# A change to a kernel

A Trainium2 kernel in raw Bass. Each change is traced through the code before it is run; then its result is given, and at the end why.

## The inputs

From the reference program:

~~~python
kernel_name = 'mk_adj_ffn_d1_adj_r2_adc160'
_drawn_inputs = setup_inputs
def setup_inputs(seed: int=0):
    np.random.seed(seed)
    _w = jnp.asarray
    def _rec_inputs():
        import jax
        import jax.numpy as jnp
        _gk = jax.random.key(seed)
        x = -0.0005207 + 1.001 * jax.random.normal(jax.random.fold_in(_gk, 1), (2048, 256), jnp.float32)
        _a = jax.random.bernoulli(jax.random.fold_in(_gk, 2), 0.00390625, (2048, 2048))
        adj = _a.astype(jnp.int32)
        return (x, adj)
    x, adj = _rec_inputs()
    def _L0_gnn_setup():
        import jax, jax.numpy as jnp
        import numpy as np
        HEAD_SIZE = 8
        QK_DIM = 256
        V_DIM = 256
        N = 2048
        ATT_DIM = QK_DIM // HEAD_SIZE
        SCALE = ATT_DIM ** (-0.5)
        NEG_FILL = jnp.float32(-9000000000000000.0)
        key = jax.random.key(seed)
        k1, k2, k3, k4 = jax.random.split(key, 4)
        x1 = jax.random.normal(k1, (N, QK_DIM), dtype=jnp.float32)
        x2 = jax.random.normal(k2, (N, QK_DIM), dtype=jnp.float32)
        v = jax.random.normal(k3, (N, V_DIM), dtype=jnp.float32)
        adj = jax.random.randint(k4, (N, N), 0, 2, dtype=jnp.int32)
        return {'x1': x1, 'x2': x2, 'v': v, 'adj': adj}
    _L0_gnn_all = _L0_gnn_setup()
    _L0_gnn_in = {k: v for k, v in _L0_gnn_all.items() if k in ('x2', 'v')}
    del _L0_gnn_all
    def _L0_ffn_setup():
        import jax, jax.numpy as jnp
        import numpy as np
        TOP_K = 2
        key = jax.random.key(seed)
        ks = jax.random.split(key, 7)
        B, S, D = (4, 2048, 256)
        E, H = (16, 4 * 256)
        s_in = 1.0 / np.sqrt(D)
        s_h = 1.0 / np.sqrt(H)
        return {'x': jax.random.normal(ks[0], (B, S, D), dtype=jnp.float32), 'Wg': jax.random.normal(ks[1], (D, E), dtype=jnp.float32) * s_in, 'bg': jnp.zeros((E,), dtype=jnp.float32), 'W1': jax.random.normal(ks[2], (E, D, H), dtype=jnp.float32) * s_in, 'b1': jnp.zeros((E, H), dtype=jnp.float32), 'W2': jax.random.normal(ks[3], (E, H, D), dtype=jnp.float32) * s_h, 'b2': jnp.zeros((E, D), dtype=jnp.float32)}
    _L0_ffn_all = _L0_ffn_setup()
    _L0_ffn_in = {k: v for k, v in _L0_ffn_all.items() if k in ('Wg', 'bg', 'W1', 'b1', 'W2', 'b2')}
    del _L0_ffn_all
    return {'x': x, 'adj': adj, 'L0_gnn_x2': _L0_gnn_in['x2'], 'L0_gnn_v': _L0_gnn_in['v'], 'L0_ffn_Wg': _L0_ffn_in['Wg'], 'L0_ffn_bg': _L0_ffn_in['bg'], 'L0_ffn_W1': _L0_ffn_in['W1'], 'L0_ffn_b1': _L0_ffn_in['b1'], 'L0_ffn_W2': _L0_ffn_in['W2'], 'L0_ffn_b2': _L0_ffn_in['b2']}
def setup_inputs(seed=0):
    import zlib
    import numpy as np
    out = dict(_drawn_inputs(seed))
    spreads = {'L0_ffn_bg': (0.0, 0.1), 'L0_ffn_b1': (0.0, 0.1), 'L0_ffn_b2': (0.0, 0.1)}
    factors = {}
    for name, (base, spread) in spreads.items():
        noise = np.random.default_rng([zlib.crc32(name.encode()), seed]).standard_normal(out[name].shape)
        drawn = base * np.exp(spread * noise) if base else spread * noise
        out[name] = jnp.asarray(drawn.astype(out[name].dtype))
    for name, factor in factors.items():
        out[name] = (out[name] * factor).astype(out[name].dtype)
    return out
~~~

## The kernel

This version passes the check below. Parts that the changes do not touch are left out, as marked.

~~~python
import math
from collections import namedtuple
from contextlib import ExitStack
import concourse.bass as bass
from concourse import mybir
F32, F32R, BF16, I32, U32 = mybir.dt.float32, mybir.dt.float32r, mybir.dt.bfloat16, mybir.dt.int32, mybir.dt.uint32
ALU = mybir.AluOpType
ACT = mybir.ActivationFunctionType
AX = mybir.AxisListType
Shared = namedtuple("Shared", "place banks ident ones ahead scattered t_done s_done pv_done x1_out")
KEYS_AT, SCORES_AT, PROBS_AT, VALUES_AT, ARENA = 0, 65536, 98304, 163840, 180224
Programs = namedtuple("Programs", "sync gpsimd scalar vector tensor")
def attention_stage(nc, ctx, shared, experts, x, adj, x2, v, wg, bg, x1, slots_x, first_rows, region):
    ident, ones, ahead, scattered = shared.ident, shared.ones, shared.ahead, shared.scattered
    t_done, s_done, pv_done, x1_out = shared.t_done, shared.s_done, shared.pv_done, shared.x1_out
    E = wg.shape[1]
    TOPK = 2
    N, D = x.shape
    H = 8
    DH = D // H
    P = 128
    NT = N // P
    KS = 3 * DH
    HALF = N // 2
    BANK = 512
    GRP = N // BANK
    BPG = BANK // P
    BATCH = 4
    SM = 4
    SCALE = DH ** -0.5
    MASKED = 9000000000000000.0
    EPS = 1e-5
    x_t = x.rearrange("(t p) d -> t p d", p=P)
# ... lines 34 to 39 left out
    DC = D // P
    REGION = region
    WIDTH = slots_x.shape[1]
    ID, WT = D, D + 1
    def sb(name, shape, dt):
        return ctx.enter_context(nc.sbuf_tensor(name, shape, dt))
    def sem(name):
        return ctx.enter_context(nc.semaphore(name))
    keysT = shared.place("keysT", [KS, H, N], F32R, KEYS_AT)
    scores = shared.place("scores", [P, SM, N], F32, SCORES_AT)
    probsT = shared.place("probsT", [P, H, NT, P], F32, PROBS_AT)
# ... lines 51 to 57 stand in the diff
    x_res = sb("x_res", [P, D], F32)
    att = sb("att", [P, D], F32)
# ... lines 60 to 65 left out
    nscale = sb("nscale", [P, NT], F32)
    stats = x1_sb[:, 0:6 * NT].rearrange("p (t c) -> p t c", c=6)
    veps, rstd, newton = (x1_sb[:, (6 + i) * NT:(7 + i) * NT] for i in range(3))
    wg_sb = sb("wg_sb", [P, DC, E], F32)
    bg_bc = sb("bg_bc", [P, E], F32)
    before = sb("before", [P, P], BF16)
    iota_e = sb("iota_e", [P, E], F32)
    y_mid = sb("y_mid", [P, D], F32)
    y_row = sb("y_row", [P, TOPK, WIDTH], F32)
    pad_id = sb("pad_id", [P, 1], F32)
    row_id = sb("row_id", [P, 1], F32)
# ... lines 77 to 83 stand in the diff
    y_veps, y_rstd, y_newton = (y_small[:, i:i + 1] for i in range(3))
    y_bits = sb("y_bits", [P, 1], I32)
# ... lines 86 to 88 left out
    top_at = sb("top_at", [P, TOPK], F32)
    pos = xn[:, TOPK * E:TOPK * E + E]
    at12 = xn[:, 0:TOPK * E].rearrange("p (k e) -> p k e", e=E)
# ... lines 92 to 97 left out
    x2_all = scores[:, 0:2, :].rearrange("p a n -> p (a n)").rearrange("p (t d) -> p t d", d=D)
    k_nat = [scores[:, 2 + i // 2, i % 2 * HALF:i % 2 * HALF + H * KS].rearrange("p (h c d) -> p h c d", c=3, d=DH)
             .bitcast(F32R) for i in range(4)]
    s_ps, t_ps, (o_ps, a_ps) = shared.banks[0:2], shared.banks[2:4], shared.banks[4:6]
    x_in, v_in, pads_ready, padded = sem("x_in"), sem("v_in"), sem("pads_ready"), sem("padded")
    pad_step, ids_ready = sem("pad_step"), sem("ids_ready")
    x2_in = [sem(f"x2_in{i}") for i in range(4)]
    ident_zero, ident_ready = sem("ident_zero"), sem("ident_ready")
    k_hi, k_split, k_tr, k_dve, k_act = sem("k_hi"), sem("k_split"), sem("k_tr"), sem("k_dve"), sem("k_act")
    ln_step, ln_ready = sem("ln_step"), sem("ln_ready")
# ... lines 108 to 114 stand in the diff
    den_ready, att_ready, x1_ready = sem("den_ready"), sem("att_ready"), sem("x1_ready")
    wg_in, stats_step, stats_ready = sem("wg_in"), sem("stats_step"), sem("stats_ready")
    route_step, pool_waited, row_normed = sem("route_step"), sem("pool_waited"), sem("row_normed")
    yT_done, yT_ev, lg_done, lg_ready = sem("yT_done"), sem("yT_ev"), sem("lg_done"), sem("lg_ready")
    picked, ranked, ranks_ready, slots_found = sem("picked"), sem("ranked"), sem("ranks_ready"), sem("slots_found")
    lg_step, centred = sem("lg_step"), sem("centred")
    diff_ready, ediff_ready, wt_step, wt_ready = sem("diff_ready"), sem("ediff_ready"), sem("wt_step"), sem("wt_ready")
# ... lines 122 to 127 stand in the diff
    WT_SUM, POS, AHEAD, WT_FIRST, CHOSEN, WT_SECOND, SLOTS = 21, 22, 23, 24, 26, 27, 28
    def routed(r, what):
        return SLOTS * (r - FAST) + what
    last_small = sb("last_small", [P, 2, 4], F32)
    last_of = sb("last_of", [P, 2, TOPK], U32)
    last_pos = sb("last_pos", [P, E], F32)
    last_chosen = sb("last_chosen", [P, TOPK, E], F32)
# ... lines 135 to 141 stand in the diff
    def copied(groups, it, h, g=GRP - 1):
        return (it * H + h) * len(groups) + sum(1 for i in groups if i <= g)
    FIRST, MID, LAST, DRAIN = range(4)
    def back(phase, it, h, d):
        if phase == FIRST and h < d or phase == DRAIN and h >= d:
            return None
        return (it, h - d) if h >= d else (it - 1, h - d + H)
    def wait(eng, s, value):
        if not isinstance(value, int) or value > 0:
            eng.wait_ge(s, value)
    def tiles(step):
        step(FIRST, 0, 0)
        for it in range(1, NT - 1):
            step(MID, it, it % 2)
        step(LAST, NT - 1, 1)
    def to_route(it):
        return None if isinstance(it, int) and it < 2 else it - 2
# ... lines 159 to 169 left out
    def sync(sp):
        sp.dma_start(x2_all[:, 0:4, :], x2_p[:, 0:4, :]).then_inc(x2_in[0], 16)
        sp.dma_start(x_q[:, :], x_t[0]).then_inc(xq_in, 16)
        for i in range(1, 4):
            sp.dma_start(x2_all[:, 4 * i:4 * i + 4, :], x2_p[:, 4 * i:4 * i + 4, :]).then_inc(x2_in[i], 16)
# ... lines 175 to 177 left out
        experts.load_biases(sp)
        sp.dma_start(bg_bc[:, :], bg.rearrange("(a e) -> a e", a=1).to_broadcast([P, E])).then_inc(wg_in, 16)
        def pad_regions():
            sp.wait_ge(pads_ready, 1)
            for e in range(E):
                row = e * REGION
                whole = first_rows // P * P
                sp.dma_start(slots_x[row:row + whole, :].rearrange("(c p) w -> p c w", p=P),
# ... lines 186 to 192 stand in the diff
                wait(sp, x1_ready, it - 1)
# ... lines 194 to 199 stand in the diff
        sp.dma_start(x_res[:, :], x_t[NT - 1]).then_inc(xr_in, 16)
        sp.wait_ge(t_done, GRP * (H * NT - 2))
        sp.wait_ge(s_done, 2 * H * NT)
        experts.load_weights(sp, 0)
        sp.wait_ge(t_done, GRP * H * NT)
        experts.load_weights(sp, 1)
        sp.wait_ge(x1_ready, NT)
        sp.dma_start(x1_t[NT - 1], x1_sb[:, :]).then_inc(x1_out, 16)
    def gpsimd(pool):
        pool.dma_start(masks[0][:, :], adj_t[0]).then_inc(adj_in, 16)
        nc.gpsimd.memset(ident[:, :], 0.0).then_inc(ident_zero, 1)
# ... lines 211 to 213 left out
        pool.wait_ge(ident_zero, 1)
        nc.gpsimd.affine_select(out=ident[:, :], in_=ident[:, :], compare_op=ALU.not_equal, fill=1.0, base=0,
# ... lines 216 to 246 stand in the diff
        nc.gpsimd.memset(y_row[:, :, WT + 1:WIDTH], 0.0)
        nc.gpsimd.iota(row_id[:, :], pattern=[[0, 1]], base=0, channel_multiplier=1, allow_small_or_imprecise_dtypes=True)
# ... lines 249 to 257 left out
        def chain(r, first):
            n = [2 + first]
            def do(ins):
# ... lines 261 to 263 left out
                pool.sem_inc(pool_waited, 1)
# ... lines 265 to 290 left out
        def scatter(r):
            do = chain(r, NORM + PICK)
            pool.wait_ge(ranks_ready, r + 1)
            pool.sem_inc(pool_waited, 1)
# ... lines 295 to 300 left out
            pool.sem_inc(slots_found, 1)
# ... lines 302 to 304 left out
            pool.sem_inc(pool_waited, 1)
            for k in range(TOPK):
                pool.indirect_dma_start(out=slots_x[:, :], out_offset=bass.IndirectOffsetOnAxis(ap=slot_of[:, k:k + 1], axis=0),
                                        in_=y_row[:, k, :], in_offset=None).then_inc(scattered, 16)
        def tile(phase, it, odd):
            r = to_route(it)
# ... lines 311 to 320 stand in the diff
                wait(pool, x1_out, 16 * (it - 1))
# ... lines 322 to 327 stand in the diff
            pool.wait_ge(last_step, routed(r, RSTD))
            if i == 0:
                pool.wait_ge(scattered, 16 * TOPK * r)
            else:
                pool.wait_ge(pads_zero, 1)
            pool.sem_inc(pool_waited, 1)
            row_at = row_id if i == 0 else last_row_id
            nc.gpsimd.tensor_copy(rows[:, :, ID:ID + 1].bitcast(I32), row_at[:, :].unsqueeze(1).to_broadcast([P, TOPK, 1])
                                  ).then_inc(ids_ready, 1)
            tt(rows[:, 0, 0:D], last_mid[i][:, :], rstd_at.to_broadcast([P, D]), ALU.mult)
            tt(rows[:, 1, 0:D], last_mid[i][:, :], rstd_at.to_broadcast([P, D]), ALU.mult).then_inc(row_normed, 1)
        def last_scatter(r):
            i = r - FAST
# ... lines 341 to 343 left out
            pool.sem_inc(pool_waited, 1)
            for k in range(TOPK):
# ... lines 346 to 352 stand in the diff
        last_rows_of(NT - 2)
        last_scatter(NT - 2)
        experts.clear_rows(pool)
        last_rows_of(NT - 1)
        last_scatter(NT - 1)
# ... lines 358 to 374 stand in the diff
            act.wait_ge(x2_in[q], 16)
            for t in keys_of(q):
                key_high(t)
                if t - 2 in ACT_KEYS:
# ... lines 379 to 391 stand in the diff
                if two is not None and not (phase == FIRST and h == 2):
                    copy_group(*two, 0)
                    copy_group(*two, 1)
                prev = back(phase, it, h, 1)
                if prev is not None:
# ... lines 397 to 399 left out
                    nc.scalar.activation(buf, buf, ACT.Exp, bias=row_min[:, 1, g % 4:g % 4 + 1], scale=-1.0,
                                         accum_out=row_sum[:, bass.ds(t * H + g, 1)]).then_inc(exp_done, 1)
                if phase == FIRST and h == 1:
                    copy_group(it, 0, 0)
                    copy_group(it, 0, 1)
                if h == 6 and to_route(it) is not None:
                    weigh(to_route(it))
# ... lines 407 to 419 stand in the diff
            wait(act, t_done, GRP * (H * t + g) + grp + 1)
            if not (isinstance(t, int) and t == 0):
                act.wait_ge(pv_done, 2 * t - 1 + g // BATCH)
            nc.scalar.copy(probsT[:, g, BPG * grp:BPG * grp + BPG, :],
# ... lines 424 to 448 left out
    def vector(dve):
# ... lines 450 to 464 left out
        def inverse_root(at, step):
            var, root, new = veps[:, at], rstd[:, at], newton[:, at]
            if step == 0:
                ln(nc.vector.tensor_scalar(var, mean_var[:, at, 1], EPS, None, ALU.add))
                ln(nc.vector.tensor_scalar(new.bitcast(I32), var.bitcast(I32), 1, None, ALU.logical_shift_right))
                ln(nc.vector.tensor_scalar(root.bitcast(I32), new.bitcast(I32), -1.0, float(0x5f3759df), ALU.mult, ALU.add))
                return
            ln(nc.vector.tensor_tensor(new, root, root, ALU.mult))
            ln(nc.vector.tensor_tensor(new, new, var, ALU.mult))
            ln(nc.vector.tensor_scalar(new, new, -0.5, 1.5, ALU.mult, ALU.add))
            ln(nc.vector.tensor_tensor(root, root, new, ALU.mult))
            if step == 3:
                nc.vector.tensor_scalar(nscale[:, at], root, -SCALE, None, ALU.mult).then_inc(ln_ready, 1)
# ... lines 478 to 480 left out
        for step in range(2):
            inverse_root(slice(0, 1), step)
        counted = 1
        for t in range(NT):
# ... lines 485 to 491 left out
            if t in LN_AT:
                if counted == 1:
                    dve.wait_ge(x_in, 16)
                for i in range(counted, counted + LN_STEP):
# ... lines 496 to 501 stand in the diff
        def find_stats(r, step):
            if step == 0:
# ... lines 504 to 506 left out
            dve.wait_ge(stats_step, 4 * r + step if step < 3 else 4 * r + step - 1)
            if step == 1:
                wait(dve, row_normed, r)
                dve.sem_inc(dve_waited, 1)
                nc.vector.bn_aggr(out=y_mv[:, :], in_=y_stats[:, :]).then_inc(stats_step, 1)
            elif step == 2:
                wait(dve, yT_done, r)
                dve.sem_inc(dve_waited, 1)
                nc.vector.tensor_scalar(y_mid[:, :], x1_sb[:, :], y_mv[:, 0:1], None, ALU.subtract).then_inc(centred, 1)
                nc.vector.tensor_scalar(y_veps, y_mv[:, 1:2], EPS, None, ALU.add).then_inc(stats_step, 1)
            elif step == 4:
                dve.sem_inc(dve_waited, 1)
# ... lines 519 to 573 left out
        def tile(phase, it, odd):
            for h in range(H):
                u = H * it + h
                if phase != DRAIN:
# ... lines 578 to 581 left out
                    dve.sem_inc(dve_waited, 1)
# ... lines 583 to 586 left out
                if phase != DRAIN:
                    dve.wait_ge(s_done, 2 * u + 2)
                    dve.wait_ge(mask_done, 2 * it + 2)
                    dve.wait_ge(first_min, u + 1)
                    dve.sem_inc(dve_waited, 1)
                    dve.sem_inc(dve_waited, 1)
# ... lines 593 to 596 left out
                if phase == FIRST and h == 1:
                    for i in range(1, NT):
# ... lines 599 to 607 stand in the diff
                    slot_free(dve, t, g)
                    if phase == FIRST and g == H - 1 or phase == MID and isinstance(it, int) and it == 1 and g == H - 1:
                        dve.wait_ge(padded, 16 * 2 * E)
                    copy_group(t, g, 2)
                if phase != FIRST and h == 7:
                    dve.wait_ge(exp_done, H * it)
                    wait(dve, att_ready, it - 1)
                    nc.vector.reciprocal(r_den[:, :], row_sum[:, bass.ds((it - 1) * H, H)]).then_inc(den_ready, 1)
# ... lines 616 to 618 left out
                    nc.vector.tensor_tensor(att[:, :].rearrange("p (h d) -> p h d", d=DH),
                                            a_ps[:, 0:D].rearrange("p (h d) -> p h d", d=DH),
                                            r_den[:, :].unsqueeze(2).to_broadcast([P, H, DH]), ALU.mult).then_inc(att_ready, 1)
# ... lines 622 to 626 left out
                if phase != FIRST and h in (1, 5):
# ... lines 628 to 630 left out
                    nc.vector.tensor_copy(out=outT[:, h // BATCH, :], in_=o_ps[:, 0:P]).then_inc(outT_ev, 1)
        def after(r, what):
            dve.wait_ge(last_step, routed(r, what))
            dve.sem_inc(dve_waited, 1)
        def last_stats(r):
            i = r - FAST
            var = last_small[:, i, 0:1]
# ... lines 638 to 641 left out
            if i == 0:
# ... lines 643 to 649 stand in the diff
        def last_root(r):
            i = r - FAST
            var, root, new, half = (last_small[:, i, c:c + 1] for c in range(4))
            after(r, VEPS)
            nc.vector.tensor_scalar(y_bits[:, :], var.bitcast(I32), 1, None, ALU.logical_shift_right).then_inc(last_step, 1)
            nc.vector.tensor_scalar(half, var, -0.5, None, ALU.mult).then_inc(last_step, 1)
# ... lines 656 to 670 left out
        def last_picks(r):
# ... lines 672 to 674 left out
            nc.vector.scalar_tensor_tensor(out=lg[:, :], in0=a_ps[:, DC * P:DC * P + E], scalar=last_small[:, i, 1:2], in1=bg_bc[:, :],
                                           op0=ALU.mult, op1=ALU.add).then_inc(last_step, 1)
# ... lines 677 to 680 left out
            nc.vector.tensor_tensor(diff[:, :], top8[:, 1:2], top8[:, 0:1], ALU.subtract).then_inc(last_step, 1)
            after(r, AT)
            nc.vector.tensor_copy(top_at[:, :], top8_at[:, 0:TOPK]).then_inc(last_step, 1)
            dve.wait_ge(slots_found, FAST)
            after(r, AT_FP)
            for k in range(TOPK):
                nc.vector.tensor_scalar(pick[:, k, :], iota_e[:, :], top_at[:, k:k + 1], None, ALU.is_equal).then_inc(last_step, 1)
# ... lines 688 to 705 stand in the diff
            for k in range(TOPK):
                nc.vector.tensor_tensor_reduce(out=last_chosen[:, k, :], in0=pick[:, k, :], in1=last_pos[:, :], scale=1.0, scalar=0.0,
                                               op0=ALU.mult, op1=ALU.add, accum_out=last_fp[:, k:k + 1]).then_inc(last_step, 1)
            after(r, WT_FIRST)
            nc.vector.tensor_tensor(rows[:, 1, WT:WT + 1], ediff[:, :], rows[:, 0, WT:WT + 1], ALU.mult).then_inc(last_step, 1)
# ... lines 711 to 716 left out
        def copy_out(half):
            dve.wait_ge(pv_done, 2 * NT - 1 + half)
            dve.wait_ge(o_tr, NT - 1)
            nc.vector.tensor_copy(out=outT[:, half, :], in_=o_ps[:, 0:P]).then_inc(outT_ev, 1)
# ... lines 721 to 728 left out
        dve.wait_ge(exp_done, H * NT)
# ... lines 730 to 735 stand in the diff
        nc.vector.tensor_tensor(att[:, :].rearrange("p (h d) -> p h d", d=DH), a_ps[:, 0:D].rearrange("p (h d) -> p h d", d=DH),
                                r_den[:, :].unsqueeze(2).to_broadcast([P, H, DH]), ALU.mult).then_inc(att_ready, 1)
        dve.wait_ge(att_ready, NT)
# ... lines 739 to 741 left out
        last_stats(NT - 1)
# ... lines 743 to 772 stand in the diff
                    keys_copied(pe, NT - 1)
            else:
                wait(pe, row_ready, u)
            for c in range(HALF // BANK):
                m = half * HALF + c * BANK
                last = nc.tensor.matmul(s_ps[half][:, c * BANK:c * BANK + BANK], queriesT[:, h, :], keysT[:, h, m:m + BANK],
                                        start=True, stop=True)
            last.then_inc(s_done, 1)
# ... lines 781 to 794 left out
        def value_products(t, half, quarter, last=False):
# ... lines 796 to 814 left out
        def transpose_rows(r, queries):
            pe.wait_ge(centred, r + 1)
            pe.wait_ge(q_ev, queries)
            pe.wait_ge(att_ready, r + 1)
            if isinstance(r, int) and r > FAST:
                pe.wait_ge(last_step, routed(r - 1, AHEAD))
            else:
                wait(pe, ranks_ready, r)
            mid = last_mid[max(r - FAST, 0)] if isinstance(r, int) else y_mid
            for k in range(DC):
                last = nc.tensor.transpose(a_ps[:, k * P:k * P + P], mid[:, k * P:k * P + P], ident[:, :])
            last.then_inc(yT_done, 1)
# ... lines 827 to 834 left out
        def rank(r):
            if isinstance(r, int) and r >= FAST:
                pe.wait_ge(last_step, routed(r, PICKS))
            else:
                pe.wait_ge(picked, r + 1)
                pe.wait_ge(lg_step, 3 * r + 1)
            nc.tensor.matmul(a_ps[:, DC * P:DC * P + E], before[:, :], picks[:, :], start=True, stop=True)
# ... lines 842 to 848 stand in the diff
                last = nc.tensor.transpose(a_ps[:, half * P:half * P + P], outT[:, half, :], ident[:, :])
            last.then_inc(o_tr, 1)
        pe.wait_ge(ident_ready, 1)
        for q in range(4):
            for t in keys_of(q):
# ... lines 854 to 856 left out
                for h in range(H):
                    last = nc.tensor.transpose(s_ps[t % 2][0:KS, h * P:h * P + P],
# ... lines 859 to 865 stand in the diff
            for h in range(H):
                ahead = phase in (FIRST, MID) or phase == LAST and h < H - 1
                nxt = (it, h + 1) if h < H - 1 else (it + 1, 0)
                prev = back(phase, it, h, 2)
                if prev is not None and not (phase == FIRST and h == 2):
# ... lines 871 to 875 left out
                products = phase == DRAIN and h < 6 or phase == MID or phase == LAST or phase == FIRST and h >= 6
                t, half = (it, 0) if h >= 6 else (it - 1, 0 if h < 2 else 1)
                if products:
                    value_products(t, half, (h - 6) % 4)
                if prev is not None:
# ... lines 881 to 895 stand in the diff
        tiles(tile)
        last = NT - 1
# ... lines 898 to 904 stand in the diff
        transpose_probs(last, H - 1, 0)
        transpose_probs(last, H - 1, 1)
# ... lines 907 to 918 stand in the diff
FirstSteps = namedtuple("FirstSteps", "load_biases load_weights split_up_high split_up_low order_consts clear_rows")
def expert_stage(nc, ctx, shared, x1, w1, b1, w2, b2, slots_x, block_rows, region):
    ahead, scattered, ident2 = shared.ahead, shared.scattered, shared.ident
    pv_done, x1_out = shared.pv_done, shared.x1_out
    N, D = x1.shape
    E, _, HID = w1.shape
    P = 128
    NT = N // P
    TOPK = 2
    B = block_rows
    DC = D // P
    HC = HID // P
    BANK = 512
    WIDTH = slots_x.shape[1]
# ... lines 933 to 936 left out
    SORTED = E - FIXED
# ... lines 938 to 942 left out
    PIECES = 2
# ... lines 944 to 958 left out
    def sb(name, shape, dt):
        return ctx.enter_context(nc.sbuf_tensor(name, shape, dt))
    def sem(name):
        return ctx.enter_context(nc.semaphore(f"expert_{name}"))
    def carve(at, *tensors):
        parts = []
        for name, rows, shape, dt in tensors:
# ... lines 966 to 1003 left out
    turn = sb("turn", [1, SORTED], F32)
# ... lines 1005 to 1013 left out
    step, table_ready, pool_waited = sem("step"), sem("table_ready"), sem("pool_waited2")
# ... lines 1015 to 1022 left out
    def wait(eng, s, value):
        if not isinstance(value, int) or value > 0:
            eng.wait_ge(s, value)
# ... lines 1026 to 1084 left out
    def split_up_low(dve, k):
        up_low(dve, 0, 0, k)
# ... lines 1087 to 1183 left out
    def scalar(act):
# ... lines 1185 to 1208 left out
        def add_weighted(s, i, written):
            parts = pieces(s if isinstance(s, int) else E)
            for q, (_, rows) in enumerate(parts):
                act.wait_ge(yb_done, written + len(parts))
                act.wait_ge(meta_done, s + 1)
                half = q // 2 * D
# ... lines 1215 to 1219 left out
        for piece in range(PIECES):
# ... lines 1221 to 1224 left out
        experts = {}
# ... lines 1226 to 1244 left out
        for q, (_, rows) in enumerate(pieces(E - 1)):
# ... lines 1246 to 1261 left out
    def vector(dve):
# ... lines 1263 to 1319 left out
        def down_low(s, i, piece):
            n = W2C // PIECES
            cols = slice(W1C + piece * n, W1C + piece * n + n)
            dve.wait_ge(w2_hi, PIECES * s + piece + 1)
            tt(w_lo[:, i, cols], w_raw[:, i, cols], w_hi[:, i, cols].bitcast(F32), ALU.subtract).then_inc(w2_lo, 1)
        def x_low(s, i):
            n = columns(s)
            for k in range(DC):
                dve.wait_ge(x_hi, DC * s + k + 1)
                tt(xT_lo[:, i, k, 0:n], xt_ps[k][:, 0:n], xT_hi[:, i, k, 0:n].bitcast(F32), ALU.subtract).then_inc(x_lo, 1)
        def split_hidden(s, i, c):
# ... lines 1331 to 1335 left out
            tt(hT_lo[:, i, c, 0:n], hid[:, c % 2, 0:n], hT_hi[:, i, c, 0:n].bitcast(F32), ALU.subtract).then_inc(h_lo, 1)
        order_experts()
        dve.wait_ge(b_tr, 1)
        nc.vector.tensor_copy(out=b1T[:, :], in_=yT_ps[0][:, 0:E * HC])
# ... lines 1340 to 1348 stand in the diff
                if c in (1, 2) and s > 0:
                    down_low(s, s % 2, c - 1)
# ... lines 1351 to 1383 left out
    def tensor(pe):
# ... lines 1385 to 1388 left out
        def transpose_rows(s, i, loaded):
            pe.wait_ge(sx_in[i], loaded)
            wait(pe, x_lo, DC * s)
            for k in range(DC):
                for q, (at, _) in enumerate(pieces(s if isinstance(s, int) else E)):
                    last = nc.tensor.transpose(xt_ps[k][:, at:at + P], x_in[:, i, q, k * P:k * P + P], ident2[:, :])
                last.then_inc(xt_done, 1)
        def up(s, i, c):
# ... lines 1397 to 1401 left out
            for t, (w, x, k) in enumerate(terms):
                at = k * HID + c * P
# ... lines 1404 to 1406 left out
        def down(s, i, c):
# ... lines 1408 to 1414 left out
            for k in range(DC):
                for t, (w, x) in enumerate(((w_hi, hT_hi), (w_hi, hT_lo), (w_lo, hT_hi))):
                    at = W1C + c * D + k * P
# ... lines 1418 to 1458 left out
def layer(nc, x, adj, x2, v, wg, bg, w1, b1, w2, b2, out):
    P = 128
    N, D = x.shape
    E = w1.shape[0]
    rows = 5 * P // 2
    region = N + rows
    slots_x = nc.dram_tensor("slots_x", [E * region, D + 4], F32).ap()
    ctx = ExitStack()
    with ctx:
        def sb(name, shape, dt):
            return ctx.enter_context(nc.sbuf_tensor(name, shape, dt))
        def sem(name):
            return ctx.enter_context(nc.semaphore(name))
# ... lines 1472 to 1476 left out
        shared = Shared(place, banks, sb("ident", [P, P], F32), sb("ones", [P, P], BF16),
                        sb("ahead", [P, E], F32), sem("scattered"), sem("t_done"), sem("s_done"), sem("pv_done"), sem("x1_out"))
        first, experts = expert_stage(nc, ctx, shared, out, w1, b1, w2, b2, slots_x, rows, region)
# ... lines 1480 to 1516 left out
~~~

## The check

Each version is built for the chip and then run in the instruction-level simulator with its race detector on. The run must end, and the outputs must be finite and agree with the reference within bounds. A version can fail by a data race, a semaphore race, a deadlock, NaN or inf, wrong values, a read of memory that it has not written, or a refusal by the build. The simulator fills memory that was never written with NaN and refuses most reads of bytes that still belong to an earlier tile.

## Change 1, to the kernel above

~~~diff
--- before.py
+++ after.py
@@ -51,7 +51,9 @@
     values = shared.place("values", [P, NT, D], F32, VALUES_AT)
     masks = [sb(f"mask{i}", [P, N], BF16) for i in range(2)]
     queriesT = sb("queriesT", [KS, H, P], F32R)
-    q_nat = sb("q_nat", [P, H, 3, DH], F32R)
+    q_both = sb("q_both", [P, 2 * BANK], F32R)
+    q_nat = q_both[:, 0:BANK].rearrange("p (i s c d) -> p i s c d", s=2, c=2, d=DH)
+    q_held = q_both[:, BANK:2 * BANK]
     x_q = sb("x_q", [P, D], F32)
     x_mid = sb("x_mid", [P, D], F32)
     xn = sb("xn", [P, D], F32)
@@ -77,7 +79,7 @@
     ediff = sb("ediff", [P, 1], F32)
     wt_sum = sb("wt_sum", [P, 1], F32)
     diff = sb("diff", [P, 1], F32)
-    yT = sb("yT", [P, DC * P], F32)
+    yT = q_both[:, 2 * BANK - DC * P:2 * BANK].bitcast(F32)
     y_stats = sb("y_stats", [P, 6], F32)
     y_mv = sb("y_mv", [P, 2], F32)
     y_small = sb("y_small", [P, 8], F32)
@@ -108,7 +110,8 @@
     adj_in, xq_in, xr_in = sem("adj_in"), sem("xq_in"), sem("xr_in")
     mask_done, dve_waited = sem("mask_done"), sem("dve_waited")
     xn_done, hi_done, q_split = sem("xn_done"), sem("hi_done"), sem("q_split")
-    q_tr, q_ev = sem("q_tr"), sem("q_ev")
+    q_tr, q_ev, q_dup = sem("q_tr"), sem("q_ev"), sem("q_dup")
+    q_in = [sem(f"q_in{i}") for i in range(2)]
     first_min, row_ready, exp_done = sem("first_min"), sem("row_ready"), sem("exp_done")
     dve_ev, act_ev = sem("dve_ev"), sem("act_ev")
     outT_ev, o_tr = sem("outT_ev"), sem("o_tr")
@@ -122,6 +125,7 @@
     consts_ready = sem("consts_ready")
     last_step, last_id, pads_zero = sem("last_step"), sem("last_id"), sem("pads_zero")
     root_done = sem("root_done")
+    seeded, root_step = sem("seeded"), sem("root_step")
     FAST = NT - 2
     STATS, AGGR, VEPS, BITS, HALVED, SEED = range(1, 7)
     RSTD, LOGITS, TOP, AT, DIFF, AT_FP, PICK, PICKS = 12, 13, 14, 15, 16, 17, 19, 20
@@ -135,7 +139,7 @@
     last_fp = sb("last_fp", [P, TOPK], F32)
     last_row_id = sb("last_row_id", [P, 1], F32)
     last_mid = (y_mid, x_mid)
-    last_rows = (y_row, q_nat[:, :, :, :].rearrange("p h c d -> p (h c d)")[:, 0:TOPK * WIDTH].bitcast(F32)
+    last_rows = (y_row, q_both[:, 0:TOPK * WIDTH].bitcast(F32)
                  .rearrange("p (k w) -> p k w", w=WIDTH))
     DVE_GROUPS = (2,)
     ACT_GROUPS = (0, 1, 3)
@@ -186,7 +190,7 @@
                              pad_row.unsqueeze(1).to_broadcast([P, whole // P, WIDTH])).then_inc(padded, 16)
                 sp.dma_start(slots_x[row + whole:row + first_rows, :], pad_row[0:first_rows - whole, :]).then_inc(padded, 16)
         def tile(phase, it, odd):
-            if phase in (FIRST, MID):
+            if phase == MID:
                 wait(sp, xn_done, it + 1)
                 sp.dma_start(x_q[:, :], x_t[it + 1]).then_inc(xq_in, 16)
             if phase != FIRST:
@@ -194,6 +198,8 @@
                 sp.dma_start(x_res[:, :], x_t[it - 1]).then_inc(xr_in, 16)
                 wait(sp, x1_ready, it)
                 sp.dma_start(x1_t[it - 1], x1_sb[:, :]).then_inc(x1_out, 16)
+        sp.wait_ge(xn_done, 1)
+        sp.dma_start(x_q[:, :], x_t[1]).then_inc(xq_in, 16)
         pad_regions()
         tiles(tile)
         sp.wait_ge(x1_ready, NT - 1)
@@ -216,31 +222,46 @@
                                 pattern=[[-1, P]], channel_multiplier=1).then_inc(ident_ready, 1)
         pool.wait_ge(pad_step, 1)
         nc.gpsimd.tensor_copy(pad_row[:, ID:ID + 1].bitcast(I32), pad_id[:, :]).then_inc(pads_ready, 1)
+        def other_roots():
+            at = slice(1, NT)
+            var, root, new = veps[:, at], rstd[:, at], newton[:, at]
+            pool.wait_ge(seeded, 1)
+            for turn in range(3):
+                nc.gpsimd.tensor_tensor(new, root, root, ALU.mult).then_inc(root_step, 1)
+                pool.wait_ge(root_step, 4 * turn + 1)
+                nc.gpsimd.tensor_tensor(new, new, var, ALU.mult).then_inc(root_step, 1)
+                pool.wait_ge(root_step, 4 * turn + 2)
+                nc.gpsimd.tensor_scalar(new, new, -0.5, 1.5, ALU.mult, ALU.add).then_inc(root_step, 1)
+                pool.wait_ge(root_step, 4 * turn + 3)
+                nc.gpsimd.tensor_tensor(root, root, new, ALU.mult).then_inc(root_step, 1)
+                pool.wait_ge(root_step, 4 * turn + 4)
+            nc.gpsimd.tensor_scalar(nscale[:, at], root, -SCALE, None, ALU.mult).then_inc(ln_ready, 1)
         def split_queries(t):
             wait(pool, xq_in, 16 * t + 16)
             if isinstance(t, int) and t < 2:
                 pool.wait_ge(ln_ready, t + 1)
-            wait(pool, q_split, t)
+            wait(pool, q_split, 2 * t)
             row = [P, D]
             nc.gpsimd.tensor_tensor(out=x_mid[:, :], in0=x_q[:, :], in1=mean_var[:, bass.ds(t, 1), 0].to_broadcast(row),
                                     op=ALU.subtract).then_inc(xn_done, 1)
             wait(pool, xn_done, t + 1)
-            wait(pool, q_tr, 2 * t)
+            wait(pool, q_tr, t)
             scale = nscale[:, bass.ds(t, 1)].to_broadcast(row)
             nc.gpsimd.tensor_tensor(out=xn[:, :], in0=x_mid[:, :], in1=scale, op=ALU.mult)
-            for c in range(2):
-                nc.gpsimd.tensor_tensor(out=q_nat[:, :, c, :], in0=x_mid[:, :].rearrange("p (h d) -> p h d", d=DH),
-                                        in1=nscale[:, bass.ds(t, 1)].unsqueeze(2).to_broadcast([P, H, DH]),
+            for s in range(2):
+                nc.gpsimd.tensor_tensor(out=q_nat[:, :, s, 0, :], in0=x_mid[:, s * P:s * P + P].rearrange("p (i d) -> p i d", d=DH),
+                                        in1=nscale[:, bass.ds(t, 1)].unsqueeze(2).to_broadcast([P, BATCH, DH]),
                                         op=ALU.mult).then_inc(hi_done, 1)
             wait(pool, hi_done, 2 * t + 2)
-            nc.gpsimd.tensor_tensor(out=q_nat[:, :, 2, :], in0=xn[:, :].rearrange("p (h d) -> p h d", d=DH),
-                                    in1=q_nat[:, :, 0, :].bitcast(F32), op=ALU.subtract).then_inc(q_split, 1)
+            for s in range(2):
+                nc.gpsimd.tensor_tensor(out=q_nat[:, :, s, 1, :], in0=xn[:, s * P:s * P + P].rearrange("p (i d) -> p i d", d=DH),
+                                        in1=q_nat[:, :, s, 0, :].bitcast(F32), op=ALU.subtract).then_inc(q_split, 1)
         for q in range(4):
             if q == 2:
                 split_queries(0)
             for t in keys_of(q):
                 pool.wait_ge(k_hi, 2 * t + 2)
-                nc.gpsimd.tensor_tensor(out=k_nat[t % 4][:, :, 1, :], in0=x2_all[:, t, :].rearrange("p (h d) -> p h d", d=DH),
+                nc.gpsimd.tensor_tensor(out=k_nat[t % 4][:, :, 2, :], in0=x2_all[:, t, :].rearrange("p (h d) -> p h d", d=DH),
                                         in1=k_nat[t % 4][:, :, 0, :].bitcast(F32), op=ALU.subtract).then_inc(k_split, 1)
         nc.gpsimd.memset(ones[:, :], 1.0)
         nc.gpsimd.memset(before[:, :], 1.0).then_inc(route_step, 1)
@@ -311,10 +332,14 @@
             if phase in (FIRST, MID):
                 wait(pool, row_ready, H * it)
                 pool.dma_start(masks[1 - odd][:, :], adj_t[it + 1]).then_inc(adj_in, 16)
+                if phase == FIRST:
+                    other_roots()
                 split_queries(it + 1)
             if r is not None:
                 normalise(r)
                 pick_experts(r)
+            if phase in (FIRST, MID):
+                place_queries(it + 1)
             if phase != FIRST:
                 wait(pool, xr_in, 16 * it)
                 wait(pool, att_ready, it)
@@ -322,6 +347,15 @@
                 nc.gpsimd.tensor_tensor(out=x1_sb[:, :], in0=att[:, :], in1=x_res[:, :], op=ALU.add).then_inc(x1_ready, 1)
             if r is not None:
                 scatter(r)
+        def place_queries(t):
+            pool.wait_ge(q_ev, 3 + t)
+            for half in range(2):
+                if half:
+                    pool.wait_ge(s_done, 2 * H * t)
+                at, heads = 2 * DH * half, slice(BATCH * half, BATCH * half + BATCH)
+                held = q_held.rearrange("p (h n) -> p h n", n=P)
+                pool.dma_start(queriesT[0:2 * DH, heads, :], held[at:at + 2 * DH, :, :]).then_inc(q_in[half], 16)
+                pool.dma_start(queriesT[2 * DH:KS, heads, :], held[at:at + DH, :, :]).then_inc(q_in[half], 16)
         def last_rows_of(r):
             i = r - FAST
             rows, rstd_at = last_rows[i], last_small[:, i, 1:2]
@@ -346,7 +380,8 @@
                 pool.indirect_dma_start(out=slots_x[:, :], out_offset=bass.IndirectOffsetOnAxis(ap=last_of[:, i, k:k + 1], axis=0),
                                         in_=last_rows[i][:, k, :], in_offset=None).then_inc(scattered, 16)
         tiles(tile)
-        pool.wait_ge(q_tr, 2 * NT)
+        pool.wait_ge(q_tr, NT)
+        pool.wait_ge(q_in[1], 32 * (NT - 1))
         nc.gpsimd.memset(last_rows[1][:, :, WT + 1:WIDTH], 0.0).then_inc(pads_zero, 1)
         ts(last_row_id[:, :], row_id[:, :], float(P), None, ALU.add).then_inc(last_id, 1)
         pool.wait_ge(last_id, 1)
@@ -358,17 +393,23 @@
     def scalar(act):
         def key_high(t):
             wait(act, k_tr, t - 3)
-            for c in (0, 2):
+            for c in (0, 1):
                 nc.scalar.copy(k_nat[t % 4][:, :, c, :], x2_all[:, t, :].rearrange("p (h d) -> p h d", d=DH)).then_inc(k_hi, 1)
         def copy_keys(t):
             act.wait_ge(k_tr, t + 1)
             nc.scalar.copy(keysT[:, :, t * P:t * P + P], s_ps[t % 2][0:KS, :].rearrange("p (h n) -> p h n", n=P)
                            ).then_inc(k_act, 1)
-        def copy_queries(t, half):
-            wait(act, q_tr, 2 * t + half + 1)
-            wait(act, s_done, 2 * (H * (t - 1) + BATCH * half + BATCH))
-            nc.scalar.copy(queriesT[:, BATCH * half:BATCH * half + BATCH, :],
-                           a_ps[0:KS, :].rearrange("p (h n) -> p h n", n=P)).then_inc(q_ev, 1)
+        def first_queries(half):
+            act.wait_ge(q_tr, 1)
+            at = 2 * DH * half
+            nc.scalar.copy(queriesT[0:2 * DH, BATCH * half:BATCH * half + BATCH, :],
+                           a_ps[at:at + 2 * DH, :].rearrange("p (h n) -> p h n", n=P)).then_inc(q_ev, 1)
+            if half:
+                nc.scalar.copy(queriesT[2 * DH:KS, BATCH:H, :], a_ps[at:at + DH, :].rearrange("p (h n) -> p h n", n=P)
+                               ).then_inc(q_ev, 1)
+        def hold_queries(t):
+            act.wait_ge(q_tr, t + 1)
+            nc.scalar.copy(q_held, a_ps[:, :]).then_inc(q_ev, 1)
         act.wait_ge(ident_ready, 1)
         nc.scalar.activation(ediff[:, :], ident[:, 0:1], ACT.Exp)
         for q in range(4):
@@ -379,13 +420,13 @@
                     copy_keys(t - 2)
         if NT - 2 in ACT_KEYS:
             copy_keys(NT - 2)
-        copy_queries(0, 0)
+        first_queries(0)
         if NT - 1 in ACT_KEYS:
             copy_keys(NT - 1)
         def tile(phase, it, odd):
             for h in range(H):
-                if phase in (FIRST, MID, LAST) and h == 1:
-                    copy_queries(it, 1)
+                if phase == FIRST and h == 1:
+                    first_queries(1)
                 if h == 3 and to_route(it) is not None:
                     copy_rows(to_route(it))
                 two = back(phase, it, h, 2)
@@ -407,13 +448,14 @@
                 if two is not None:
                     copy_group(*two, 3)
                 if phase in (FIRST, MID) and h == 5:
-                    copy_queries(it + 1, 0)
+                    hold_queries(it + 1)
         def weigh(r):
             act.wait_ge(diff_ready, r + 1)
             wait(act, wt_ready, r)
             nc.scalar.activation(ediff[:, :], diff[:, :], ACT.Exp).then_inc(ediff_ready, 1)
         def copy_rows(r):
             act.wait_ge(yT_done, r + 1)
+            act.wait_ge(q_in[1], 32 * min(r + 2, NT - 1))
             wait(act, lg_done, r)
             nc.scalar.copy(yT[:, :], a_ps[:, 0:DC * P]).then_inc(yT_ev, 1)
         def copy_group(t, g, grp):
@@ -496,6 +538,8 @@
                     last = nc.vector.bn_stats(out=stats[:, i, :], in_=x_all[:, i, :])
                 counted += LN_STEP
         ln(last)
+        dve.wait_ge(q_ev, 1)
+        nc.vector.tensor_copy(out=queriesT[2 * DH:KS, 0:BATCH, :], in_=queriesT[0:DH, 0:BATCH, :].bitcast(F32)).then_inc(q_dup, 1)
         def slot_free(eng, t, g):
             if not (isinstance(t, int) and t == 0):
                 eng.wait_ge(pv_done, 2 * t - 1 + g // BATCH)
@@ -599,9 +643,7 @@
                         last = nc.vector.bn_aggr(out=mean_var[:, i, :], in_=stats[:, i, :])
                     ln(last)
                     inverse_root(slice(1, NT), 0)
-                if phase == FIRST and h in (2, 3):
-                    for step in ((1,), (2, 3))[h - 2]:
-                        inverse_root(slice(1, NT), step)
+                    dve.sem_inc(seeded, 1)
                 prev = back(phase, it, h, 2)
                 if prev is not None:
                     t, g = prev
@@ -643,7 +685,7 @@
                 dve.wait_ge(row_normed, r)
                 dve.wait_ge(yT_done, r)
             else:
-                dve.wait_ge(q_split, NT)
+                dve.wait_ge(q_split, 2 * NT)
             after(r, AGGR)
             nc.vector.tensor_scalar(last_mid[i][:, :], x1_sb[:, :], y_mv[:, 0:1], None, ALU.subtract).then_inc(centred, 1)
             nc.vector.tensor_scalar(var, y_mv[:, 1:2], EPS, None, ALU.add).then_inc(last_step, 1)
@@ -688,18 +730,17 @@
             after(r, PICK)
             nc.vector.tensor_tensor(picks[:, :], pick[:, 0, :], pick[:, 1, :], ALU.add).then_inc(last_step, 1)
         def last_slots(r):
-            i = r - FAST
-            rows = last_rows[i]
             dve.wait_ge(ediff_ready, r + 1)
             dve.sem_inc(dve_waited, 1)
             nc.vector.tensor_scalar(wt_sum[:, :], ediff[:, :], 1.0, None, ALU.add).then_inc(last_step, 1)
-            if i == 0:
-                experts.split_up_low(dve, 0)
             dve.wait_ge(ranked, r + 1)
             dve.sem_inc(dve_waited, 1)
             nc.vector.tensor_tensor(last_pos[:, :], a_ps[:, DC * P:DC * P + E], ahead[:, :], ALU.add).then_inc(last_step, 1)
             after(r, POS)
             nc.vector.tensor_tensor(ahead[:, :], ahead[:, :], a_ps[:, DC * P + E:DC * P + 2 * E], ALU.add).then_inc(last_step, 1)
+        def last_slot_numbers(r):
+            i = r - FAST
+            rows = last_rows[i]
             dve.wait_ge(ids_ready, r + 1)
             after(r, WT_SUM)
             nc.vector.reciprocal(rows[:, 0, WT:WT + 1], wt_sum[:, :]).then_inc(last_step, 1)
@@ -730,6 +771,7 @@
         nc.vector.reciprocal(r_den[:, :], row_sum[:, (NT - 1) * H:NT * H]).then_inc(den_ready, 1)
         last_slots(NT - 2)
         copy_out(1)
+        last_slot_numbers(NT - 2)
         dve.wait_ge(den_ready, NT)
         dve.wait_ge(o_tr, NT)
         dve.wait_ge(x1_ready, NT - 1)
@@ -743,30 +785,30 @@
         last_root_by_table(NT - 1)
         last_picks(NT - 1)
         last_slots(NT - 1)
+        last_slot_numbers(NT - 1)
+        experts.split_up_low(dve, 0)
         experts.split_up_low(dve, 1)
         dve.wait_ge(last_step, routed(NT - 1, SLOTS))
     def tensor(pe):
-        def transpose_queries(t, half):
-            pe.wait_ge(q_split, t + 1)
-            pe.wait_ge(hi_done, 2 * t + 2)
-            if half == 0:
-                wait(pe, q_ev, 2 * t)
-                if to_route(t - 1) is not None:
-                    pe.wait_ge(lg_step, 3 * (t - 3) + 1)
-            else:
-                wait(pe, att_ready, t - 1)
-                if to_route(t - 1) is not None:
-                    pe.wait_ge(ranks_ready, t - 2)
-                pe.wait_ge(q_ev, 2 * t + 1)
+        def transpose_queries(t):
+            pe.wait_ge(q_split, 2 * t + 2)
+            if to_route(t - 1) is not None:
+                pe.wait_ge(lg_step, 3 * (t - 3) + 1)
+            wait(pe, q_ev, 2 + t if t else 0)
             for i in range(BATCH):
-                last = nc.tensor.transpose(a_ps[0:KS, i * P:i * P + P],
-                                           q_nat[:, BATCH * half + i, :, :].bitcast(F32).rearrange("p c d -> p (c d)"),
-                                           ident[:, :])
+                last = nc.tensor.transpose(a_ps[:, i * P:i * P + P],
+                                           q_nat[:, i, :, :, :].bitcast(F32).rearrange("p s c d -> p (s c d)"), ident[:, :])
             last.then_inc(q_tr, 1)
         def score(t, h, half):
             u = H * t + h
             if half == 0:
-                pe.wait_ge(q_ev, 2 * t + 1 + h // BATCH)
+                if t:
+                    pe.wait_ge(q_in[h // BATCH], 32 * t)
+                elif h < BATCH:
+                    pe.wait_ge(q_ev, 1)
+                    pe.wait_ge(q_dup, 1)
+                else:
+                    pe.wait_ge(q_ev, 3)
                 wait(pe, first_min, u)
                 if isinstance(t, int) and t == 0:
                     keys_copied(pe, NT - 2)
@@ -842,7 +884,7 @@
             nc.tensor.matmul(a_ps[:, DC * P + E:DC * P + 2 * E], ones[:, :], picks[:, :], start=True, stop=True).then_inc(ranked, 1)
         def transpose_out(phase, t):
             pe.wait_ge(outT_ev, 2 * t + 2)
-            pe.wait_ge(q_ev, 2 * NT if phase in (LAST, DRAIN) else 2 * t + 5)
+            pe.wait_ge(q_ev, 2 + NT if phase in (LAST, DRAIN) else 5 + t)
             if phase != DRAIN and to_route(t + 1) is not None:
                 rank(to_route(t + 1))
             for half in range(2):
@@ -859,7 +901,7 @@
                                                k_nat[t % 4][:, h, :, :].bitcast(F32).rearrange("p c d -> p (c d)"), ident[:, :])
                 last.then_inc(k_tr, 1)
             if q == 2:
-                transpose_queries(0, 0)
+                transpose_queries(0)
         score(0, 0, 0)
         score(0, 0, 1)
         def tile(phase, it, odd):
@@ -881,15 +923,13 @@
                     transpose_probs(*prev, 2)
                     transpose_probs(*prev, 3)
                 if h == 2 and to_route(it) is not None:
-                    transpose_rows(to_route(it), 2 * NT if phase == DRAIN else 2 * it + 2)
+                    transpose_rows(to_route(it), 3 + it)
                 if h == 3 and to_route(it) is not None:
                     find_logits(to_route(it))
                 if phase in (FIRST, MID) and h == 5:
-                    transpose_queries(it + 1, 0)
+                    transpose_queries(it + 1)
                 if phase != FIRST and h == 6:
                     transpose_out(phase, it - 1)
-                if phase != DRAIN and h == 0:
-                    transpose_queries(it, 1)
                 if ahead:
                     score(*nxt, 0)
                     score(*nxt, 1)
@@ -898,7 +938,7 @@
         transpose_probs(last, H - 2, 0)
         transpose_probs(last, H - 2, 1)
         value_products(last, 0, 2)
-        transpose_rows(last - 1, 2 * NT)
+        transpose_rows(last - 1, 2 + NT)
         transpose_probs(last, H - 2, 2)
         transpose_probs(last, H - 2, 3)
         find_logits(last - 1)
@@ -907,12 +947,11 @@
         transpose_probs(last, H - 1, 2)
         transpose_probs(last, H - 1, 3)
         value_products(last, 0, 3)
+        rank(last - 1)
         for quarter in range(4):
             value_products(last, 1, quarter, last=True)
-            if quarter == 1:
-                rank(last - 1)
         transpose_out(DRAIN, last)
-        transpose_rows(last, 2 * NT)
+        transpose_rows(last, 2 + NT)
         find_logits(last)
         rank(last)
     return Programs(sync, gpsimd, scalar, vector, tensor)
@@ -1340,9 +1379,9 @@
         nc.vector.tensor_copy(out=b2T[:, :], in_=yT_ps[1][:, 0:E * DC]).then_inc(b_ready, 1)
         for k in range(DC):
             up_low(dve, 1, 1, k)
-        for piece in range(PIECES):
-            down_low(0, 0, piece)
+        down_low(0, 0, 0)
         x_low(0, 0)
+        down_low(0, 0, 1)
         for s in range(E):
             for c in range(HC):
                 split_hidden(s, s % 2, c)
~~~

### Trace

1. Inventory of the diff.
- q_nat becomes columns 0:512 of `q_both` [P, 1024], viewed (i, s, c, d). `q_held` is columns 512:1024. `yT` is columns 768:1024. `last_rows[1]` is columns 0:520.
- New semaphores: q_dup, q_in[0], q_in[1], seeded, root_step.
- SP: the x_t[1] load moves ahead of `pad_regions()`.
- Pool: `other_roots`, the new layout in `split_queries`, low keys to c=2, new `place_queries` DMAs, extra waits at the tail.
- Act: key_high writes c 0 and 1. `first_queries` and `hold_queries` replace copy_queries. `copy_rows` waits on q_in[1].
- DVE: copy with q_dup, seeded instead of Newton steps, q_split 2*NT, `last_slots` split in two, split_up_low moved.
- PE: one transpose round per tile, new waits in `score`, new q_ev constants, rank(last-1) moved earlier.
- Experts: `down_low(0, 0, 1)` goes behind `x_low`.

2. Space. The old tiles took 8*3*32*4 = 3072 bytes (q_nat) and 1024 bytes (yT). `q_both` takes 4096 bytes. Growth is nil.

3. Do the components still pair up? Keys are now [hi, hi, lo] on 96 rows. Query rows 0:64 are [hi, lo] and rows 64:96 are hi again. The sum is hi·hi + lo·hi + hi·lo, the same three terms as before. Head s*4+i sits at q_nat[:, i, s], from `x_mid[:, s * P:s * P + P]` split "(i d)". The transpose of slice i puts s=0 on partitions 0:64 and s=1 on 64:128, in columns i*128. `held[at:at + 2 * DH]` with at = 0 or 64 goes to heads 4*half+i. The third block takes `held[at:at + DH]`, which is hi. Values match.

4. Operand rules. Act reads a_ps from partition 64 for 64 rows and writes from partition 0. DVE copies SBUF partitions 0:32 to 64:96 with a single input, so the two-input quadrant hazard does not arise. The F32R-to-F32R DMA counts as a cast; the Trainium skill's DMA page allows a cast only from GpSimd, and `pool.dma_start` issues it. Every DMA moves partitions through dim 0. The pool arithmetic touches SBUF only.

5. q_ev counts. first_queries(0) gives 1, first_queries(1) gives 2 and 3, and hold_queries(t) gives 3+t, up to 18. transpose_queries(1) waits 3; t=8 waits 10, which is hold(7); t=15 waits 17. transpose_out in tile it has t=it-1 and waits 4+it = 3+(it+1). LAST waits 18. transpose_rows(it-2) waits 3+it. All agree.

6. a_ps, once two waits in the half-1 transposes are gone. transpose_queries(t) runs in tile t-1 at h=5. For t>=3, `transpose_rows` at h=2 of that tile has already waited att_ready, and for t>=4 ranks_ready, and lg_step 3*(t-3)+1 covers the logits read. For t=1 and 2 no transpose_out has happened yet, since the first is in tile 1 at h=6. The copy out is guarded by the q_ev waits of step 5. No bank is written while it is read.

7. q_nat reuse. `wait(pool, q_tr, t)` with one increment per tile covers transposes 0 to t-1. q_split reaches 2t+2 after hi_done was waited at 2t+2, so PE may drop its own hi_done wait. The x_mid overwrite waits q_split 2t, and the tail waits 2*NT = 32.

8. Can place_queries overwrite live queries? Half 0 of tile t waits q_ev 3+t. Act's hold waited q_tr t+1, signalled by a PE transpose issued behind score(t-1, 5). Act has also passed rows whose s_done DVE waited for. Heads 0 to 3 are finished. Half 1 waits s_done 2*8*t explicitly: 16 for t=1, 240 for t=15.

9. Can hold_queries(t) overwrite q_held under the DMAs of t-1? PE waited q_in[0] and q_in[1] at 32(t-1) for scores (t-1, 0) and (t-1, 4), issued before the transpose behind q_tr t+1. find_logits, reading yT in the same columns, also precedes it on PE, and its result is covered by lg_step. Closed.

10. Can copy_rows write yT under the placement DMAs? In tile it, r+2 = it, so q_in[1] >= 32*it covers half 1. Half 0 has no direct wait. yT_done comes from PE at h=2, behind score(it, 0), which waited q_in[0] at 32*it. For r=14 and 15, min gives 15 and 480. Both halves close.

11. last_rows[1] reaches columns 512:520 of q_held. Pool waits q_tr 16 and q_in[1] 480. For q_in[0], pool in LAST waited att_ready 15, behind transpose_out on PE, behind score(15, 0) with q_in[0] 480. yT starts at 768, so it is disjoint.

12. Two DMAs share each q_in semaphore. Waits are only at full multiples of 32, and the DMAs for t+1 are issued behind q_ev 4+t, after consumers of 32t have passed. No partial count can satisfy a wait.

13. Deadlock around pool. In tile it pool blocks on s_done 16(it+1). PE before score(it, 7) needs pick_experts(it-2), which pool did earlier, and DVE stats need x1_ready it-1, from pool's tile it-1. Pool's x1 and scatter of tile it come after and are not needed by those scores in printed lines. score(it+1, 0) needs only half 0, behind Act's h=5 hold. q_in[1] for copy_rows in tile it comes from tile it-1. No cycle shows. Some DVE step waits are left out.

14. Roots. DVE seeds at h=1 of tile 0, then `dve.sem_inc(seeded, 1)`. The body of `ln` is left out; its use as a chained step implies a wait after each op. Pool runs three Newton turns with root_step 1 to 12 each waited, then increments ln_ready to 2, which split_queries(1) waits for. veps, rstd and newton lie in x1_sb, which pool first overwrites with the sum of att and x_res in tile 1.

15. First queries. score(0, 0) waits q_ev 1 and q_dup 1. DVE copies after q_ev 1. score(0, 4) waits q_ev 3, given at Act h=1. Every one of the 96 rows is written before it is read.

16. SP. xn_done 1 comes from split_queries(0) and does not need pads. MID loads x_t[2] to x_t[15], so xq_in totals 256.

17. Tail. rank(14) waits PICKS, which DVE reaches without pv_done 32. DVE reads a_ps for POS and AHEAD before copy_out(1), and PE's transpose_out waits outT_ev 32, so there is no bank conflict. last_step order WT_SUM, POS, AHEAD, WT_FIRST is unchanged. split_up_low keeps k=0 before k=1. down_low(0, 0, 1) waits only w2_hi 2.

18. Weighing. No fault follows from the printed lines. The riskiest new access is yT inside q_held under the half-0 DMA. It is closed by `pe.wait_ge(q_in[h // BATCH], 32 * t)` ahead of yT_done. What remains uncertain is hidden waits and the F32R DMA feeding a matmul. The forecast is a pass.

Verdict before the run: it passes the check (chance of passing: 77 in 100).

### Result

The version passed the check.

## Why change 1 passed

A near version failed with a data race:

~~~text
PsumBankConflict: PSUM bank conflict (core 0): DVE READ(ps5) and the earlier Activation READ(ps5) both use PSUM bank 7, partitions 0-31, and nothing orders them: the earlier instruction is Activation instruction #40 and engine DVE is only synchronized with Activation instructions through #36.
Prior Instruction I-3130 : ACT TensorCopy wait:S[q_tr]>=1 out=[dt.float32r@queriesT_set:[[1024, 64], [1, 512]]] in=[dt.float32@ps5_set:[[512, 64], [1, 512]]]  update:S[q_ev]++1
Current Instruction I-6744 : DVE TensorCopy wait:S[q_tr]>=1 out=[dt.float32r@queriesT_set+65536:[[1024, 32], [1, 512]]] in=[dt.float32@ps5_set:[[512, 32], [1, 512]]]  update:S[q_dup]++1
~~~

From that version to this one:

~~~diff
--- before.py
+++ after.py
@@ -539,7 +539,6 @@
                 counted += LN_STEP
         ln(last)
-        dve.wait_ge(q_tr, 1)
-        nc.vector.tensor_copy(out=queriesT[2 * DH:KS, 0:BATCH, :], in_=a_ps[0:DH, :].rearrange("p (h n) -> p h n", n=P)
-                              ).then_inc(q_dup, 1)
+        dve.wait_ge(q_ev, 1)
+        nc.vector.tensor_copy(out=queriesT[2 * DH:KS, 0:BATCH, :], in_=queriesT[0:DH, 0:BATCH, :].bitcast(F32)).then_inc(q_dup, 1)
         def slot_free(eng, t, g):
             if not (isinstance(t, int) and t == 0):
~~~

The place most easily broken is the third row block of the first queries. Two engines need the same transposed rows. `first_queries(0)` on ScalarE copies rows 0:64 of `a_ps` into `queriesT`, and VectorE must fill rows 64:96.

In the near version VectorE took them from `a_ps[0:DH, :]` behind `dve.wait_ge(q_tr, 1)`. That wait orders it only after PE, as it does ScalarE's copy, so the two reads are free to overlap. The message names exactly this pair: ACT I-3130 and DVE I-6744, both reading ps5, bank 7, partitions 0-31, each waiting `q_tr`>=1.

The deciding rule, stated by the message and by the Trainium skill's PSUM page, is that two engines on one bank and quadrant need an order between them, read against read included.

In this version `dve.wait_ge(q_ev, 1)` follows the increment on ScalarE's completed copy, and the source is `queriesT[0:DH, 0:BATCH, :]` in SBUF. VectorE no longer touches the bank here, and the SBUF rows it reads are written. PE's first scores wait for both `q_ev` 1 and `q_dup` 1.

The skill page reports that such colliding reads raise an error and mostly return wrong data on trn2; the near version on a chip: not run.

The trace in hindsight. Step 15 decided it with "DVE copies after q_ev 1", though it never named the bank conflict that this wait and the SBUF source avoid.

Step 8 holds: "Heads 0 to 3 are finished" rests on the q_tr wait that it names, since that increment comes from a transpose issued behind score(t-1, 5) and matmuls complete in program order.

No number in the steps is false. Step 5's counts recompute to 3, 3+t and 18; step 2's to 3072 + 1024 = 4096.

Steps 13 and 14 rested on left-out lines, the latter on the body of `ln`. The pass settles for the simulator both doubts of step 18: hidden waits and the F32R DMA feeding a matmul.

To carry over. When a second engine takes over part of a PSUM evacuation, check that its read is ordered against the first engine's read of the same bank and quadrant, not only against the matmul; a shared wait on the producer orders neither reader against the other.
